# A change to a kernel

A Trainium2 kernel in raw Bass. Each change is traced through the code before it is run; then its result is given, and at the end why.

## The inputs

From the reference program:

~~~python
kernel_name = 'mk_flamingo_gated_d4_seqx_r4_675da3'
~~~

The reference program's inputs, by name, type and shape:

~~~text
x: float32 [8, 112, 512]
ctx_2048: float32 [8, 375, 512]
itok_BxS_0_1023: int32 [8, 112]
mask_BxSx4224_bf0: bool [8, 112, 1056]
g_xattn: float32 [4]
g_ffn: float32 [4]
L0_xattn_W_kvc: float32 [512, 128]
L0_xattn_W_dq: float32 [512, 192]
L0_xattn_W_uq: float32 [192, 2048]
L0_xattn_W_qr: float32 [192, 1024]
L0_xattn_W_uk: float32 [128, 2048]
L0_xattn_W_kr: float32 [128, 64]
L0_xattn_W_uv: float32 [128, 2048]
L0_xattn_W_o: float32 [2048, 512]
L0_ffn_wa: float32 [512, 16]
L0_ffn_rg: float32 [16, 512, 256]
L0_ffn_rgb: float32 [16, 256]
L0_ffn_rw1: float32 [16, 512, 256]
L0_ffn_rb1: float32 [16, 256]
L0_ffn_rw2: float32 [16, 256, 512]
L0_ffn_rb2: float32 [16, 512]
L0_ffn_sg: float32 [2, 512, 256]
L0_ffn_sgb: float32 [2, 256]
L0_ffn_sw1: float32 [2, 512, 256]
L0_ffn_sb1: float32 [2, 256]
L0_ffn_sw2: float32 [2, 256, 512]
L0_ffn_sb2: float32 [2, 512]
L1_xattn_Wq: float32 [512, 512]
L1_xattn_bq: float32 [512]
L1_xattn_Wk: float32 [512, 512]
L1_xattn_bk: float32 [512]
L1_xattn_Wv: float32 [512, 512]
L1_xattn_bv: float32 [512]
L1_xattn_Wo: float32 [512, 512]
L1_xattn_bo: float32 [512]
L1_ffn_gate_w: float32 [16, 512]
L1_ffn_w_gate: float32 [16, 512, 352]
L1_ffn_w_up: float32 [16, 512, 352]
L1_ffn_w_down: float32 [16, 352, 512]
L1_ffn_sw_gate: float32 [512, 704]
L1_ffn_sw_up: float32 [512, 704]
L1_ffn_sw_down: float32 [704, 512]
L2_xattn_decay: float32 []
L2_xattn_W_in: float32 [512, 512]
L2_xattn_b_in: float32 [512]
L2_xattn_W_out: float32 [512, 512]
L2_xattn_b_out: float32 [512]
L2_xattn_gamma: float32 [512]
L2_xattn_beta: float32 [512]
L2_ffn_gate_w: float32 [16, 512]
L2_ffn_w13: float32 [16, 704, 512]
L2_ffn_w2: float32 [16, 512, 352]
L2_ffn_sw13: float32 [1408, 512]
L2_ffn_sw2: float32 [512, 704]
L3_xattn_wq: float32 [512, 512]
L3_xattn_wk: float32 [512, 512]
L3_xattn_wv: float32 [512, 512]
L3_xattn_wo: float32 [512, 512]
L3_ffn_w1: float32 [1365, 512]
L3_ffn_w3: float32 [1365, 512]
L3_ffn_w2: float32 [512, 1365]
~~~

## The kernel

This version passes the check below. Parts that the changes do not touch are left out, as marked.

~~~python
from contextlib import ExitStack
import numpy as np
import concourse.bass as bass
from concourse import mybir
F32 = mybir.dt.float32
F32R = mybir.dt.float32r
I32 = mybir.dt.int32
U32 = mybir.dt.uint32
ALU = mybir.AluOpType
ACT = mybir.ActivationFunctionType
AX_X = mybir.AxisListType.X
B, TOK, D = 8, 112, 512
NT = B * TOK
HALF = NT // 2
KD = D // 128
P = 128
TILES = NT // P
HALF_TILES = TILES // 2
MOST_TILES = TILES - HALF_TILES
T = 375
# ... lines 21 to 32 left out
E = 16
CAP = 256
BLK = 128
# ... lines 36 to 43 left out
    of = []
# ... lines 45 to 53 left out
        def sb(name, shape, dt=F32):
            return ctx.enter_context(nc.sbuf_tensor(name, shape, dt))
        self.x = sb("x", [P, TILES, D])
        self.xn_buffer = sb("xn", [128, TILES, D])
        self.xn = self.xn_buffer[:, :, :]
        self.xnT = sb("xnT", [128, KD, NT])
        self.ident = sb("ident", [128, 128])
        self.ones = sb("ones", [128, 128])
        self.before = sb("before", [P, P])
        self.tanh_g = sb("tanh_g", [128, 8])
        self.raw_g = sb("raw_g", [128, 8])
        self.eps = sb("eps", [128, 1])
# ... lines 66 to 87 left out
        self.banks = ctx.enter_context(nc.psum_tensor("bank", [128, 8, 512], F32))
        self.bank = [self.banks[:, i, :] for i in range(8)]
        self.key_ids = sb("key_ids", [P, T])
        self.ids_i = sb("ids_i", [P, TILES], I32)
        self.stats = sb("stats", [P, TILES, 6])
        self.mv = sb("mv", [P, TILES, 2])
        self.sd = sb("sd", [P, TILES])
        self.rstd = sb("rstd", [P, TILES])
# ... lines 96 to 98 left out
        self.state_rows, self.gamma, self.beta = (
            ctx.enter_context(self.nc.sbuf_tensor(n, [rows, D], F32))
            for n, rows in (("state_rows", B), ("gamma", P), ("beta", P)))
        self.select = ctx.enter_context(self.nc.sbuf_tensor("select", [B, B, TOK], F32))
    def sems(self, stage, *names):
        own = [self.nc.alloc_semaphore(f"{stage}_{n}") for n in names]
        self.used += own
        return own
# ... lines 107 to 112 left out
        loaded, made, masked = s.sems("setup", "loaded", "made", "masked")
        iota_i = ctx.enter_context(nc.sbuf_tensor("iota_i", [P, T], I32))
        block = ctx.enter_context(nc.Block())
# ... lines 116 to 126 left out
        def _(act):
            act.wait_ge(loaded, 16 * 3)
            act.activation(s.tanh_g[:, :], s.raw_g[:, :], ACT.Tanh)
# ... lines 130 to 165 left out
    shape = [BLK, MAX_BLOCKS // CLEARS * D // BLK, BLK]
# ... lines 167 to 174 left out
        stats_done, mv_done, sd_done, rstd_done, norm_done, tr_done = s.sems(
            name, "stats_done", "mv_done", "sd_done", "rstd_done", "norm_done", "tr_done")
        copied = s.sems(name, "copied")[0]
        block = ctx.enter_context(nc.Block())
# ... lines 179 to 218 left out
class Measure:
    def __init__(self, s, stage):
        self.s = s
        self.stats_done, self.mv_done, self.sd_done = s.sems(stage, "measured", "aggregated", "early_sd_done")
    def stats(self, dve, b):
        s = self.s
        dve.bn_stats(s.stats[:, b, :], s.x[:, b, :]).then_inc(self.stats_done, 1)
    def aggregate(self, dve, b, count):
        s = self.s
        if count:
            dve.wait_ge(self.stats_done, count)
        dve.bn_aggr(s.mv[:, b, :], s.stats[:, b, :]).then_inc(self.mv_done, 1)
    def roots(self, act, before=0):
        s = self.s
        act.wait_ge(self.mv_done, before + TILES - 1)
        act.activation(s.sd[:, 0:TILES - 1], s.mv[:, 0:TILES - 1, 1], ACT.Sqrt, bias=s.eps[0:P, :]).then_inc(self.sd_done, 1)
    def inverses(self, dve):
        s = self.s
        dve.wait_ge(self.sd_done, 1)
        dve.reciprocal(s.rstd[:, 0:TILES - 1], s.sd[:, 0:TILES - 1])
def measured_layernorm_stage(nc, s, name, beside=None, gate_loaded=None, beside_pool=None):
    with ExitStack() as ctx:
        sd_done, rstd_done, norm_done, tr_done, copied, parts_done, parts_copied = s.sems(
            name, "sd_done", "rstd_done", "norm_done", "tr_done", "copied", "parts_done", "parts_copied")
        if gate_loaded:
            parts = ctx.enter_context(nc.sbuf_tensor(f"{name}_parts", [128, NT], F32))
        block = ctx.enter_context(nc.Block())
        @block.sync
        def _(sp):
            if beside:
                beside(sp)
        if beside_pool:
            @block.gpsimd
            def _(pool):
                beside_pool(pool)
# ... lines 254 to 267 left out
        def _(act):
            last = slice(TILES - 1, TILES)
            act.activation(s.sd[:, last], s.mv[:, last, 1], ACT.Sqrt, bias=s.eps[0:P, :]).then_inc(sd_done, 1)
            for b in range(TILES):
                act.wait_ge(tr_done, b + 1)
                act.activation(s.xnT[:, :, b * P:(b + 1) * P],
                               s.bank[b % 4][:, 0:KD * P].rearrange("p (k t) -> p k t", k=KD), ACT.Copy)\
                   .then_inc(copied, 1)
# ... lines 276 to 305 left out
def router_stage(nc, s, name, top_k, layer, softmax, eps, shared, ring, capacity=None):
    NB = most_blocks(top_k)
    width, func, biases = shared.width, shared.func, shared.biases
    chunks = chunks_of(width)
    FC = len(chunks)
    PIECES = 2 * FC
    with ExitStack() as ctx:
        def sb(n, shape, dt=F32):
            return ctx.enter_context(nc.sbuf_tensor(f"{name}_{n}", shape, dt))
# ... lines 315 to 320 left out
        wg, wu, wd = shared.w[0]
        acted = sb("acted", [128, 2, HALF])
        hT = sb("hT", [128, FC, NT])
# ... lines 324 to 336 left out
        shifted = sb("shifted", [P, TILES, E])
# ... lines 338 to 358 left out
        upto = sb("upto", [P, E])
# ... lines 360 to 371 left out
        block = ctx.enter_context(nc.Block())
# ... lines 373 to 641 left out
class Ring:
    def __init__(self, nc, ctx, s, name, dram, width, biases):
        def sb(n, shape, dt=F32):
            return ctx.enter_context(nc.sbuf_tensor(f"{name}_{n}", shape, dt))
        self.dram, self.width, self.biases = dram, width, biases
        self.wg = sb("wg", [128, 2, KD, width])
        self.wu = sb("wu", [128, 2, KD, width])
        self.wd = sb("wd", [128, 2, len(chunks_of(width)), D])
# ... lines 650 to 672 left out
class Shared:
    def __init__(self, nc, ctx, s, name, w_gate, w_up, w_down, width, func, biases=None):
        self.name, self.dram, self.width, self.func, self.biases = name, (w_gate, w_up, w_down), width, func, biases
        FC = len(chunks_of(width))
        self.w = [[ctx.enter_context(nc.sbuf_tensor(f"{name}_shared_{n}{i}", shape, F32))
                   for n, shape in (("g", [128, KD, width]), ("u", [128, KD, width]), ("d", [128, FC, D]))] for i in range(2)]
        self.loaded = s.sems(name, "shared0", "shared1")
        self.stored = s.sems(name, "stored0", "stored1")
# ... lines 681 to 698 left out
def pairs_less_one(eng, s, top_k):
    at = 3 * MAX_BLOCKS + E
    return eng.value_load(s.table[0:1, at:at + 1], min_val=1, max_val=most_blocks(top_k) // 2 - 1)
class StateRows:
    def __init__(self, nc, ctx, s, d):
# ... lines 704 to 711 stand in the diff
        self.b_out = sb("b_out", [B, D])
        self.b_in_sum = sb("b_in_sum", [128, KD])
        self.state = sb("state", [128, KD, B])
    def load(self, sp):
        s, d = self.s, self.d
        sp.dma_start(self.w_in[:, :, :], d["l2_w_inT"].rearrange("(k p) n -> p k n", p=128)).then_inc(self.w_in_loaded, 16)
        loads = ((self.b_in[:, :], d["l2_b_in"]),
                 (self.w_out[:, :, :], d["l2_w_outT"].rearrange("(k p) n -> p k n", p=128)),
                 (self.b_out[:, :], d["l2_b_out"].partition_broadcast(B)),
                 (s.gamma[:, :], d["l2_gamma"].partition_broadcast(P)),
                 (s.beta[:, :], d["l2_beta"].partition_broadcast(P)))
        for dst, src in loads:
# ... lines 724 to 739 stand in the diff
        s = self.s
# ... lines 741 to 747 stand in the diff
        dve.wait_ge(self.loaded, 5 * 16)
        dve.tensor_scalar(self.b_in_sum[:, :], self.b_in[:, :], s.coef_sum[:, :], None, ALU.mult)\
           .then_inc(self.state_copied, 1)
# ... lines 751 to 768 stand in the diff
        g_done, u_done, act_done, h_done, y_done, y_added, extra, combined, outputs_stored = s.sems(
            name, "g_done", "u_done", "act_done", "h_done", "y_done", "y_added", "extra", "combined", "outputs_stored")
        of = Measure(s, name)
        spare = sb("spare", [128, 1])
        gathered = s.sems(name, *[f"gathered{j}" for j in range(DEPTH)])
        wg, wu, wd = shared.w[1]
        acted = sb("acted", [128, 2, HALF])
        hT = sb("hT", [128, FC, NT])
        if biases:
# ... lines 778 to 783 stand in the diff
            if biases:
                sp.dma_start(bg[:, :], biases[0][:, E + 1, :]).then_inc(extra, 16)
                sp.dma_start(bu[:, :], biases[1][:, E + 1, :]).then_inc(extra, 16)
            if state:
                sp.wait_ge(outputs_stored, 1)
                state.load(sp)
# ... lines 790 to 797 stand in the diff
                                        bass.IndirectOffsetOnAxis(ap=s.slots[:, k, b:b + 1], axis=0))\
# ... lines 799 to 808 stand in the diff
                for weight, out, done in ((wg, s.bank[2 * (q % 2)], g_done), (wu, s.bank[2 * (q % 2) + 1], u_done)):
                    for k in range(KD):
# ... lines 811 to 830 stand in the diff
            for v in range(2):
                act.wait_ge(shared.stored[v], pairs * 16 + 17)
            act.copy(spare[:, :], s.ones[:, 0:1]).then_inc(outputs_stored, 1)
            if biases:
                act.wait_ge(extra, 32)
            for q in range(PIECES):
                f0, fn = chunks[q % FC]
                act.wait_ge(g_done, q + 1)
                if q >= 2:
# ... lines 840 to 868 stand in the diff
                up = s.bank[2 * (q % 2) + 1][0:fn, 0:HALF]
                if biases:
                    dve.scalar_tensor_tensor(out=out, in0=up, scalar=bu[0:fn, c:c + 1], in1=acted[0:fn, q % 2, :],
# ... lines 872 to 901 stand in the diff
    with ExitStack() as ctx:
        def sb(n, shape, dt=F32):
            return ctx.enter_context(nc.sbuf_tensor(f"{name}_{n}", shape, dt))
        (ids_copied, tx_done, xT_copied, g_done, u_done, act_done,
         h_done, th_done, hT_copied, y_done, y_copied) = s.sems(
            name, "ids_copied", "tx_done", "xT_copied", "g_done",
            "u_done", "act_done", "h_done", "th_done", "hT_copied", "y_done", "y_copied")
        g_biased, u_biased = s.sems(name, "g_biased", "u_biased")
        w_loaded, d_loaded, xg_loaded, stored = ring.w_loaded, ring.d_loaded, ring.xg_loaded, shared.stored
        wg, wu, wd, bias_rows = ring.wg, ring.wu, ring.wd, ring.bias_rows
# ... lines 912 to 918 left out
        hT = sb("hT", [128, 2, FC, BLK])
        y = sb("y", [BLK, 2, D])
        bank_g, bank_u, bank_x, bank_h, bank_y = s.bank[0:2], s.bank[2:4], s.bank[4], s.bank[5], s.bank[6:8]
        block = ctx.enter_context(nc.Block())
# ... lines 923 to 956 left out
        def _(pe):
# ... lines 958 to 967 left out
            def look_up(n):
                return (pe.value_load(s.table[0:1, bass.ds(n, 1)], min_val=0, max_val=1),
                        [pe.value_load(s.table[0:1, bass.ds(n + (w + 1) * MAX_BLOCKS, 1)], min_val=1,
                                       max_val=1 + load_inc(layer) * E // 2) for w in range(2)])
# ... lines 972 to 983 left out
            def turn_h(n, v, m):
                pe.wait_ge(h_done, n + 3)
# ... lines 986 to 989 left out
            def down(n, v, m, entry):
# ... lines 991 to 995 left out
                for c, (f0, fn) in enumerate(chunks):
                    mm = pe.matmul(bank_y[v][:, :], hT[0:fn, v, c, :],
                                   wd[0:fn, bass.ds(at, 1), c, :].rearrange("p o f -> p (o f)"),
                                   start=(c == 0), stop=(c == FC - 1))
                mm.then_inc(y_done, 1)
            def first():
# ... lines 1002 to 1018 stand in the diff
        @block.scalar
        def _(act):
            act.sem_inc(xT_copied, 1)
            act.sem_inc(stored[0], 1)
# ... lines 1023 to 1028 left out
            def hidden(n, v, m):
                act.wait_ge(g_done if bias_rows is None else g_biased, n + 1)
                act.wait_ge(h_done, n + 1)
                gate = bank_g[v][:, 0:width] if bias_rows is None else biased_g[:, v, :]
                act.activation(acted[:, v, :], gate, func).then_inc(act_done, 1)
# ... lines 1034 to 1044 left out
            def last(n, v, m):
# ... lines 1046 to 1050 left out
        def _(dve):
# ... lines 1052 to 1061 left out
            def product(n, v, m):
# ... lines 1063 to 1076 left out
            def copy_hT(n, v, m):
                dve.wait_ge(th_done, n + 3)
                dve.wait_ge(y_done, n + 1)
                whole, rest = width // 128, width % 128
# ... lines 1081 to 1091 left out
            def last(n, v, m):
# ... lines 1093 to 1097 left out
def routed_ffn(nc, s, d, layer, top_k, width, func, softmax, eps, capacity=None, then_recurrence=False):
    dram = tuple(d[f"l{layer}_{n}"] for n in ("wg", "wu", "wd"))
    biases = tuple(d[f"l{layer}_{n}"] for n in ("bg", "bu", "bd")) if layer == 0 else None
    bias_rows = d["l0_bias_rows"] if layer == 0 else None
    with ExitStack() as own:
        shared = Shared(nc, own, s, f"f{layer}", *dram, width, func, biases)
        with ExitStack() as of_ring:
            gate_loaded = s.sems(f"r{layer}", "gate_loaded")[0]
# ... lines 1106 to 1110 left out
            measured_layernorm_stage(nc, s, f"ln{2 * layer + 1}", beside=loads, gate_loaded=gate_loaded)
            router_stage(nc, s, f"r{layer}", top_k, layer, softmax, eps, shared, ring, capacity)
            routed_blocks_stage(nc, s, f"f{layer}b", layer, top_k, ring, shared, width, func)
        if then_recurrence:
            s.recurrence_vectors(own)
# ... lines 1116 to 1122 stand in the diff
            return ctx.enter_context(nc.sbuf_tensor(f"l2s_{n}", shape, F32))
        self.s = s
        self.loaded, self.exp_done, self.step, self.summed = s.sems("l2s", "loaded", "exp_done", "step", "summed")
        self.decay = sb("decay", [128, 1])
        self.decay_exp = sb("decay_exp", [128, 1])
# ... lines 1128 to 1131 left out
        self.weighted = sb("weighted", [128, 2, T])
    def load(self, sp, d):
        sp.dma_start(self.decay[:, :], d["l2_decay"].partition_broadcast(128)).then_inc(self.loaded, 16)
    def exponential(self, act):
        act.wait_ge(self.loaded, 16)
        act.activation(self.decay_exp[:, :], self.decay[:, :], ACT.Exp, scale=-1.0).then_inc(self.exp_done, 1)
# ... lines 1138 to 1159 left out
class ProjectWeights:
    def __init__(self, nc, ctx, s):
        def sb(n, shape, dt=F32):
            return ctx.enter_context(nc.sbuf_tensor(f"l0w_{n}", shape, dt))
        self.loaded = s.sems("l0w", "loaded")[0]
# ... lines 1165 to 1175 left out
def latent_project_stage(nc, s, d, a, w):
    with ExitStack() as ctx:
        def sb(n, shape, dt=F32):
            return ctx.enter_context(nc.sbuf_tensor(f"l0p_{n}", shape, dt))
# ... lines 1180 to 1184 left out
        w_kvc, w_kr, w_dq, ids_i, loaded = w.kvc, w.kr, w.dq, w.ids, w.loaded
# ... lines 1186 to 1189 left out
        block = ctx.enter_context(nc.Block())
        @block.sync
        def _(sp):
            sums.load(sp, d)
            a.load_weights(sp, d, 0)
            clear_scratch(sp, s)
# ... lines 1196 to 1282 left out
        def sb(n, shape, dt=F32):
            return ctx.enter_context(nc.sbuf_tensor(f"l0a_{n}", shape, dt))
# ... lines 1285 to 1288 left out
        of = Measure(s, "l0a")
        w_uq, w_uk, w_uv, w_o, w_qr0, w_qr1, loaded = a.w_uq, a.w_uk, a.w_uv, a.w_o, a.w_qr0, a.w_qr1, a.w_loaded
# ... lines 1291 to 1305 left out
        block = ctx.enter_context(nc.Block())
# ... lines 1307 to 1317 left out
        def _(sp):
            with sp.Fori(1, NG) as g:
                sp.wait_ge(w_done, g * W_DONE - W_DONE + 2 + GH)
                a.load_weights(sp, d, g)
# ... lines 1322 to 1506 left out
            def add(g, i):
                dve.wait_ge(y_done, g * TILES + i + 1)
                dve.wait_ge(y_added, 1 + g * TILES + i)
                dve.scalar_tensor_tensor(out=s.x[:, i, :], in0=s.bank[7][:, :],
                                         scalar=s.tanh_g[:, 0:1], in1=s.x[:, i, :],
                                         op0=ALU.mult, op1=ALU.add).then_inc(y_added, 1)
            def measure(g, b):
                dve.wait_ge(y_added, 1 + g * TILES + b + 1)
                dve.memset(spare[:, :], 0.0)
                of.stats(dve, b)
            def aggregate(g, b):
                dve.wait_ge(of.stats_done, g * TILES + b + 1)
                dve.memset(spare[:, :], 0.0)
                of.aggregate(dve, b, 0)
# ... lines 1521 to 1542 left out
        def sb(n, shape):
            return ctx.enter_context(nc.sbuf_tensor(f"l1w_{n}", shape, F32))
# ... lines 1545 to 1563 left out
def heads_attention_stage(nc, s, d, w):
    N = NG * B
    VB = 128
    with ExitStack() as ctx:
        def sb(n, shape, dt=F32):
            return ctx.enter_context(nc.sbuf_tensor(f"l1a_{n}", shape, dt))
# ... lines 1570 to 1574 left out
        of = Measure(s, "l1a")
# ... lines 1576 to 1589 left out
        block = ctx.enter_context(nc.Block())
# ... lines 1591 to 1618 left out
        def _(pool):
            pool.wait_ge(const, 64)
            pool.tensor_scalar(b_o[:, :], b_o[:, :], s.tanh_g[:, 1:2], None, ALU.mult).then_inc(o_added, 1)
            pool.wait_ge(o_added, 1)
            for b in range(TILES):
                pool.tensor_tensor(s.x[:, b, :], s.x[:, b, :], b_o[:, :], ALU.add).then_inc(o_added, 1)
# ... lines 1625 to 1724 left out
        def _(act):
# ... lines 1726 to 1743 left out
            def divide(i, j):
                act.wait_ge(inv_done, i + 1)
                act.activation(p[:, i % 2, j, :], p[:, i % 2, j, :], ACT.Copy,
                               scale=inv[:, i % 2, j:j + 1]).then_inc(p_done, 1)
# ... lines 1748 to 1773 left out
        def _(dve):
# ... lines 1775 to 1800 left out
            def add(i):
# ... lines 1802 to 1805 left out
                dve.wait_ge(y_done, m + 1)
                if m >= TILES:
                    dve.wait_ge(y_added, m - TILES + 1)
                else:
                    dve.wait_ge(o_added, t + 2)
                dve.scalar_tensor_tensor(out=s.x[:, t, :], in0=s.bank[7][:, :],
                                         scalar=s.tanh_g[:, 1:2], in1=s.x[:, t, :],
                                         op0=ALU.mult, op1=ALU.add).then_inc(y_added, 1)
                if i >= (NG - 1) * B:
                    dve.wait_ge(y_added, m + 1)
                    of.stats(dve, t)
                    of.aggregate(dve, t, t + 1)
            for i in range(N + 1):
# ... lines 1819 to 1823 left out
                if i < N:
                    invert(i)
                    add_value_bias(i)
                if i:
# ... lines 1828 to 1920 stand in the diff
        self.matrices = [ctx.enter_context(nc.sbuf_tensor(f"l3w_{n}", [128, KD, D], F32)) for n in "qkvo"]
    def load(self, sp, d):
        for dst, n, loaded in zip(self.matrices, "qkvo", self.loaded):
            sp.dma_start(dst[:, :, :], d[f"l3_w_{n}T"].rearrange("(k p) n -> p k n", p=128)).then_inc(loaded, 16)
def cache_attention_stage(nc, s, d, w, t):
    with ExitStack() as ctx:
        def sb(n, shape, dt=F32):
            return ctx.enter_context(nc.sbuf_tensor(f"l3a_{n}", shape, dt))
        (v_loaded0, v_loaded1, qk_done, qk_copied, vn_done, vn_copied, s_done, max_done, shift, e_done,
         inv_done, p_done, pt_done, pt_copied, zt_done, zt_copied, y_done, y_added) = s.sems(
# ... lines 1931 to 1933 left out
        of = Measure(s, "l3a")
# ... lines 1935 to 1952 left out
        block = ctx.enter_context(nc.Block())
# ... lines 1954 to 2118 left out
class Below:
    def __init__(self, nc, ctx, s, t):
        self.t = t
        self.done, self.tern_done = s.sems("f3", "below_done", "tern_done")
        self.rows = ctx.enter_context(nc.sbuf_tensor("f3_below", [128, 2, D], F32))
# ... lines 2124 to 2132 left out
def ternary_ffn_stage(nc, s, d, t, less):
    UNIT = 3
# ... lines 2135 to 2137 left out
    PIECES = 2 * L3_CHUNKS
    with ExitStack() as ctx:
        def sb(n, shape, dt=F32):
            return ctx.enter_context(nc.sbuf_tensor(f"f3_{n}", shape, dt))
        xhi_done, xlo_done, g_done, u_done, act_done, h_done, hi_done, lo_done, y_done, y_added = s.sems(
            "f3", "xhi_done", "xlo_done", "g_done", "u_done", "act_done", "h_done", "hi_done",
            "lo_done", "y_done", "y_added")
# ... lines 2145 to 2149 left out
        hT = sb("hT", [128, 2, 2, UNIT, NT], F32R)
        block = ctx.enter_context(nc.Block())
# ... lines 2152 to 2154 left out
        def _(sp):
            for c in range(RAWS, L3_CHUNKS):
                sp.wait_ge(tern_done, 3 * (c - RAWS + 1))
                t.load(sp, d, c)
        @block.gpsimd
        def _(pool):
            for i in range(2, 3 * L3_CHUNKS):
                less.make(pool, i)
# ... lines 2163 to 2247 left out
            def add(u):
                for b in range(TILES):
                    dve.wait_ge(y_done, u * TILES + b + 1)
                    if u:
                        dve.wait_ge(y_added, (u - 1) * TILES + b + 1)
                    dve.scalar_tensor_tensor(out=s.x[:, b, :], in0=s.bank[4 + (u * TILES + b) % 4][0:P, :],
                                             scalar=t.output_scale[0:P, :], in1=s.x[:, b, :],
                                             op0=ALU.mult, op1=ALU.add).then_inc(y_added, 1)
# ... lines 2256 to 2272 left out
        block = ctx.enter_context(nc.Block())
        @block.sync
        def _(sp):
            sp.dma_start(out.rearrange("b t d -> (b t) d").rearrange("(n p) d -> p n d", p=P), s.x[:, :, :]).then_inc(stored, 16)
            sp.wait_ge(stored, 16)
class Latent:
    def __init__(self, nc, ctx, s):
        def sb(name, shape):
            return ctx.enter_context(nc.sbuf_tensor(f"l0_{name}", shape, F32))
# ... lines 2282 to 2307 left out
    def __init__(self, nc, ctx):
        def sb(name, shape):
            return ctx.enter_context(nc.sbuf_tensor(f"l3_{name}", shape, F32))
        self.magnitudes = sb("magnitudes", [128, 3, L3_CHUNKS])
        self.total = sb("total", [128, 3])
        self.scale = sb("scale", [128, 3])
        self.half = sb("half", [128, 6])
        self.output_scale = sb("output_scale", [128, 1])
    def raws(self, nc, ctx, s):
        self.raw = ctx.enter_context(nc.sbuf_tensor("l3_raw", [128, RAWS, 3, D], F32))
        self.loaded = s.sems("l3", *[f"raw_loaded{j}" for j in range(RAWS)])
# ... lines 2319 to 2429 left out
def kernel(**inputs):
# ... lines 2431 to 2434 left out
    dram = {k[3:]: nc.dram_tensor(k, v.shape, mybir.dt.from_np(v.dtype), kind="ExternalInput").ap()
# ... lines 2436 to 2439 left out
~~~

## The check

Each version is built for the chip and then run in the instruction-level simulator with its race detector on. The run must end, and the outputs must be finite and agree with the reference within bounds. A version can fail by a data race, a semaphore race, a deadlock, NaN or inf, wrong values, a read of memory that it has not written, or a refusal by the build. The simulator fills memory that was never written with NaN and refuses most reads of bytes that still belong to an earlier tile.

## Change 1, to the kernel above

~~~diff
--- before.py
+++ after.py
@@ -704,8 +704,8 @@
         def sb(n, shape):
             return ctx.enter_context(nc.sbuf_tensor(f"l2a_{n}", shape, F32))
         self.s, self.d = s, d
-        self.w_in_loaded, self.loaded, self.state_done, self.state_copied, self.rows_done, self.rows_copied = s.sems(
-            "l2a", "w_in_loaded", "loaded", "state_done", "state_copied", "rows_done", "rows_copied")
+        self.w_in_loaded, self.loaded, self.state_done, self.state_copied, self.rows_done, self.rows_copied, self.prepared = s.sems(
+            "l2a", "w_in_loaded", "loaded", "state_done", "state_copied", "rows_done", "rows_copied", "prepared")
         self.w_in = sb("w_in", [128, KD, D])
         self.w_out = sb("w_out", [128, KD, D])
         self.b_in = sb("b_in", [128, KD])
@@ -724,16 +724,16 @@
             sp.dma_start(dst, src).then_inc(self.loaded, 16)
     def prepare(self, pool):
         s = self.s
-        pool.tensor_copy(s.select[:, :, :], s.ident[0:B, 0:B].unsqueeze(2).to_broadcast([B, B, TOK]))
+        pool.tensor_copy(s.select[:, :, :], s.ident[0:B, 0:B].unsqueeze(2).to_broadcast([B, B, TOK])).then_inc(self.prepared, 1)
         pool.wait_ge(self.loaded, 5 * 16)
         for vector in (s.beta, s.gamma):
-            pool.tensor_scalar(vector[:, :], vector[:, :], s.tanh_g[0:P, 2:3], None, ALU.mult)
+            pool.tensor_scalar(vector[:, :], vector[:, :], s.tanh_g[0:P, 2:3], None, ALU.mult).then_inc(self.prepared, 1)
     def state_product(self, pe):
         s = self.s
         pe.wait_ge(self.w_in_loaded, 16)
         for m in range(KD):
             for k in range(KD):
-                mm = pe.matmul(s.bank[4][:, m * B:(m + 1) * B], self.w_in[:, k, m * 128:(m + 1) * 128],
+                mm = pe.matmul(s.bank[7][:, m * B:(m + 1) * B], self.w_in[:, k, m * 128:(m + 1) * 128],
                                s.ctx_sums[:, k, :], start=(k == 0), stop=(k == KD - 1))
         mm.then_inc(self.state_done, 1)
     def rows_product(self, pe):
@@ -741,7 +741,7 @@
         pe.wait_ge(self.loaded, 5 * 16)
         pe.wait_ge(self.state_copied, KD + 1)
         for k in range(KD):
-            mm = pe.matmul(s.bank[5][0:B, :], self.state[:, k, :], self.w_out[:, k, :], start=(k == 0), stop=(k == KD - 1))
+            mm = pe.matmul(s.bank[7][0:B, :], self.state[:, k, :], self.w_out[:, k, :], start=(k == 0), stop=(k == KD - 1))
         mm.then_inc(self.rows_done, 1)
     def copy_state(self, dve):
         s = self.s
@@ -751,18 +751,21 @@
         dve.wait_ge(self.state_copied, 1)
         dve.wait_ge(self.state_done, 1)
         for m in range(KD):
-            dve.tensor_scalar(self.state[:, m, :], s.bank[4][:, m * B:(m + 1) * B], self.b_in_sum[:, m:m + 1], 1.0 / T,
+            dve.tensor_scalar(self.state[:, m, :], s.bank[7][:, m * B:(m + 1) * B], self.b_in_sum[:, m:m + 1], 1.0 / T,
                               ALU.add, ALU.mult).then_inc(self.state_copied, 1)
     def copy_rows(self, dve):
         s = self.s
         dve.wait_ge(self.rows_done, 1)
-        dve.tensor_tensor(s.state_rows[:, :], s.bank[5][0:B, :], self.b_out[:, :], ALU.add).then_inc(self.rows_copied, 1)
+        dve.tensor_tensor(s.state_rows[:, :], s.bank[7][0:B, :], self.b_out[:, :], ALU.add).then_inc(self.rows_copied, 1)
 def combine_stage(nc, s, name, shared, layer, top_k, d=None):
     width, func, biases = shared.width, shared.func, shared.biases
     chunks = chunks_of(width)
     FC = len(chunks)
     PIECES = 2 * FC
     DEPTH = 8
+    BANKS = 3 if d else 4
+    gathers = [(k, b) for tiles in (range(HALF_TILES), range(HALF_TILES, TILES)) for k in range(top_k) for b in tiles]
+    last_of = {b: j for j, (k, b) in enumerate(gathers)}
     with ExitStack() as ctx:
         def sb(n, shape, dt=F32):
             return ctx.enter_context(nc.sbuf_tensor(f"{name}_{n}", shape, dt))
@@ -778,6 +781,7 @@
             bg, bu = sb("bg", [128, FC]), sb("bu", [128, FC])
         rows = sb("rows", [P, DEPTH, D])
         state = StateRows(nc, ctx, s, d) if d else None
+        recurrence = Recurrence(nc, ctx, s, of) if d else None
         block = ctx.enter_context(nc.Block())
         @block.sync
         def _(sp):
@@ -790,8 +794,7 @@
         @block.gpsimd
         def _(pool):
             pool.wait_ge(outputs_stored, 1)
-            for j in range(top_k * TILES):
-                k, b = j // TILES, j % TILES
+            for j, (k, b) in enumerate(gathers):
                 if j >= DEPTH:
                     pool.wait_ge(combined, j - DEPTH + 1)
                 pool.indirect_dma_start(rows[:, j % DEPTH, :], None, s.slot_rows,
@@ -799,10 +802,12 @@
                     .then_inc(gathered[j % DEPTH], 16)
             if state:
                 state.prepare(pool)
+                pool.wait_ge(state.prepared, 3)
+                recurrence.shift_and_weigh(pool)
         @block.tensor
         def _(pe):
             pe.wait_ge(shared.loaded[1], 16 * 4)
-            for q in range(PIECES):
+            def piece(q):
                 half, (f0, fn) = q // FC, chunks[q % FC]
                 if q >= 2:
                     pe.wait_ge(h_done, q - 1)
@@ -811,20 +816,37 @@
                         mm = pe.matmul(out[0:fn, 0:HALF], weight[:, k, f0:f0 + fn],
                                        s.xnT[:, k, half * HALF:(half + 1) * HALF], start=(k == 0), stop=(k == KD - 1))
                     mm.then_inc(done, 1)
+            def product(b):
+                pe.wait_ge(h_done, FC if b < HALF_TILES else PIECES)
+                if b >= BANKS:
+                    pe.wait_ge(y_added, b - BANKS + 1)
+                for c, (f0, fn) in enumerate(chunks):
+                    mm = pe.matmul(s.bank[4 + b % BANKS][0:P, :], hT[0:fn, c, b * P:(b + 1) * P], wd[0:fn, c, :],
+                                   start=(c == 0), stop=(c == FC - 1))
+                mm.then_inc(y_done, 1)
+            for q in range(FC + 1):
+                piece(q)
                 if state and q == 2:
                     state.state_product(pe)
+            for b in range(HALF_TILES):
+                product(b)
+            for q in range(FC + 1, PIECES):
+                piece(q)
                 if state and q == 4:
                     state.rows_product(pe)
             if state:
+                pe.wait_ge(state.prepared, 1)
                 pe.wait_ge(state.rows_copied, 1)
-            for b in range(TILES):
-                pe.wait_ge(h_done, FC if b < HALF_TILES else 2 * FC)
-                if b >= 4:
-                    pe.wait_ge(y_added, b - 3)
-                for c, (f0, fn) in enumerate(chunks):
-                    mm = pe.matmul(s.bank[4 + b % 4][0:P, :], hT[0:fn, c, b * P:(b + 1) * P], wd[0:fn, c, :],
-                                   start=(c == 0), stop=(c == FC - 1))
-                mm.then_inc(y_done, 1)
+                pe.wait_ge(h_done, PIECES - 1)
+                recurrence.spread_row(pe, 0)
+                recurrence.spread_row(pe, 1)
+            for b in range(HALF_TILES, TILES):
+                product(b)
+                if state and b < HALF_TILES + 2:
+                    recurrence.spread_row(pe, b - 1)
+            if state:
+                for b in range(HALF_TILES + 1, TILES):
+                    recurrence.spread_row(pe, b)
         @block.scalar
         def _(act):
             pairs = pairs_less_one(act, s, top_k)
@@ -840,29 +862,42 @@
                     act.wait_ge(h_done, q - 1)
                 kind = dict(bias=bg[0:fn, q % FC:q % FC + 1]) if biases else {}
                 act.activation(acted[0:fn, q % 2, :], s.bank[2 * (q % 2)][0:fn, 0:HALF], func, **kind).then_inc(act_done, 1)
-            of.roots(act)
+            if recurrence:
+                recurrence.scale(act)
+            else:
+                of.roots(act)
         @block.vector
         def _(dve):
-            added = [0]
-            def combine_some(upto, own=0):
-                if own:
-                    dve.wait_ge(y_added, own)
-                for j in range(added[0], min(upto, top_k * TILES)):
-                    k, b = j // TILES, j % TILES
+            added, own, measured = [0], [0], [0]
+            def share(pieces, products):
+                columns = 2 * KD * HALF * pieces + FC * D * products
+                return min(len(gathers), len(gathers) * columns //
+                           (2 * KD * HALF * PIECES + FC * D * (HALF_TILES if state else TILES)))
+            def combine_some(upto):
+                for j in range(added[0], upto):
+                    k, b = gathers[j]
                     dve.wait_ge(gathered[j % DEPTH], 16 * (j // DEPTH + 1))
-                    if j >= TILES:
-                        dve.wait_ge(combined, j - TILES + 1)
+                    group = HALF_TILES if b < HALF_TILES else MOST_TILES
+                    if k:
+                        dve.wait_ge(combined, j - group + 1)
+                    if b < own[0]:
+                        dve.wait_ge(y_added, b + 1)
                     dve.scalar_tensor_tensor(out=s.x[:, b, :], in0=rows[:, j % DEPTH, :],
                                              scalar=s.weights[:, b, k:k + 1], in1=s.x[:, b, :],
                                              op0=ALU.mult, op1=ALU.add).then_inc(combined, 1)
                     added[0] += 1
-            if biases:
-                dve.wait_ge(extra, 32)
-            combine_some(2)
-            for q in range(PIECES):
+                    measure()
+            def measure():
+                b = measured[0]
+                while b < own[0] and last_of[b] < added[0]:
+                    dve.wait_ge(combined, last_of[b] + 1)
+                    dve.wait_ge(y_added, b + 1)
+                    of.stats(dve, b)
+                    of.aggregate(dve, b, b + 1)
+                    b += 1
+                measured[0] = b
+            def hidden(q):
                 half, c, (f0, fn) = q // FC, q % FC, chunks[q % FC]
-                if state and q == 5:
-                    state.copy_rows(dve)
                 dve.wait_ge(u_done, q + 1)
                 dve.wait_ge(act_done, q + 1)
                 out = hT[0:fn, c, half * HALF:(half + 1) * HALF]
@@ -872,30 +907,135 @@
                                              op0=ALU.add, op1=ALU.mult).then_inc(h_done, 1)
                 else:
                     dve.tensor_tensor(out, up, acted[0:fn, q % 2, :], ALU.mult).then_inc(h_done, 1)
+            def add(b):
+                dve.wait_ge(y_done, b + 1)
+                dve.wait_ge(combined, added[0])
+                dve.scalar_tensor_tensor(out=s.x[:, b, :], in0=s.bank[4 + b % BANKS][0:P, :],
+                                         scalar=s.tanh_g[0:P, 4 + layer:5 + layer], in1=s.x[:, b, :],
+                                         op0=ALU.mult, op1=ALU.add).then_inc(y_added, 1)
+                own[0] += 1
+                measure()
+            if biases:
+                dve.wait_ge(extra, 32)
+            for q in range(FC + 1):
+                hidden(q)
                 if state and q == 3:
                     state.copy_state(dve)
-                combine_some(2 + 4 * (q + 1))
-            measured = [0]
-            def measure(own):
-                ready = min(own, added[0] - (top_k - 1) * TILES)
-                tiles = range(measured[0], ready)
-                for b in tiles:
-                    dve.wait_ge(combined, (top_k - 1) * TILES + b + 1)
-                    dve.wait_ge(y_added, b + 1)
-                    of.stats(dve, b)
-                for b in tiles:
-                    of.aggregate(dve, b, b + 1)
-                measured[0] = max(measured[0], ready)
-            rest = top_k * TILES - added[0]
-            for b in range(TILES):
-                dve.wait_ge(y_done, b + 1)
-                dve.wait_ge(combined, added[0])
-                dve.scalar_tensor_tensor(out=s.x[:, b, :], in0=s.bank[4 + b % 4][0:P, :],
-                                         scalar=s.tanh_g[0:P, 4 + layer:5 + layer], in1=s.x[:, b, :],
-                                         op0=ALU.mult, op1=ALU.add).then_inc(y_added, 1)
-                combine_some(top_k * TILES - rest + (b + 1) * rest // TILES, own=b + 1)
-                measure(b + 1)
+                combine_some(share(q + 1, 0))
+            for b in range(HALF_TILES):
+                add(b)
+                combine_some(share(FC + 1, b + 1))
+            for q in range(FC + 1, PIECES):
+                hidden(q)
+                if state and q == 4:
+                    state.copy_rows(dve)
+                combine_some(share(q + 1, HALF_TILES))
+            if recurrence:
+                recurrence.add_and_measure(dve, add)
+                return
+            for b in range(HALF_TILES, TILES):
+                add(b)
+                combine_some(share(PIECES, b + 1))
             of.inverses(dve)
+class Recurrence:
+    GROUPS = (slice(0, 3), slice(3, 5), slice(5, 7))
+    def __init__(self, nc, ctx, s, of_x):
+        def sb(n, shape):
+            return ctx.enter_context(nc.sbuf_tensor(f"l2r_{n}", shape, F32))
+        self.s, self.of_x, self.of = s, of_x, Measure(s, "l2r")
+        (self.beta_added, self.spread, self.own_sd_done, self.own_rstd_done, self.x_scaled, self.x_normed, self.row_added,
+         self.stats_done, self.mv_done, self.sd_done, self.rstd_done, self.shifted, self.normed, self.weighted,
+         self.finished) = s.sems(
+            "l2r", "beta_added", "spread", "own_sd_done", "own_rstd_done", "x_scaled", "x_normed", "row_added",
+            "stats_done", "mv_done", "sd_done", "rstd_done", "shifted", "normed", "weighted", "finished")
+        self.shift = sb("shift", [P, TILES])
+        self.own_shift = sb("own_shift", [P, TILES])
+        self.own_sd = sb("own_sd", [P, TILES])
+        self.rstd = sb("rstd", [P, TILES])
+        self.mv = sb("mv", [P, TILES, 2])
+    def spread_row(self, pe, b):
+        s = self.s
+        if b >= 4:
+            pe.wait_ge(self.row_added, b - 3)
+        select = s.select[:, :, :].rearrange("r b t -> r (b t)")
+        pe.matmul(s.bank[b % 4][0:P, :], select[:, b * P:(b + 1) * P], s.state_rows[:, :], start=True, stop=True)\
+          .then_inc(self.spread, 1)
+    def shift_and_weigh(self, pool):
+        s = self.s
+        for n in range(TILES + 3):
+            if n < TILES:
+                pool.wait_ge(self.x_normed, n + 1)
+                pool.tensor_tensor(s.x[:, n, :], s.x[:, n, :], s.beta[:, :], ALU.add).then_inc(self.beta_added, 1)
+            if n >= 3:
+                b = n - 3
+                pool.wait_ge(self.normed, b + 1)
+                pool.tensor_tensor(s.xn[:, b, :], s.xn[:, b, :], s.gamma[:, :], ALU.mult).then_inc(self.weighted, 1)
+    def own_root(self, act, group):
+        s, of = self.s, self.GROUPS[group]
+        act.wait_ge(self.of_x.mv_done, of.stop)
+        act.activation(self.own_sd[:, of], s.mv[:, of, 1], ACT.Sqrt, bias=s.eps[0:P, :]).then_inc(self.own_sd_done, 1)
+    def own_inverse(self, dve, group):
+        s, of = self.s, self.GROUPS[group]
+        dve.wait_ge(self.own_sd_done, group + 1)
+        dve.reciprocal(s.rstd[:, of], self.own_sd[:, of]).then_inc(self.own_rstd_done, 1)
+        dve.wait_ge(self.own_rstd_done, group + 1)
+        dve.scalar_tensor_tensor(out=self.own_shift[:, of], in0=s.mv[:, of, 0], scalar=-1.0, in1=s.rstd[:, of],
+                                 op0=ALU.mult, op1=ALU.mult).then_inc(self.x_scaled, 1)
+    def scale(self, act):
+        s = self.s
+        self.own_root(act, 0)
+        for n in range(TILES + 3):
+            if n < TILES:
+                act.wait_ge(self.x_scaled, 1 if n < 3 else 2 if n < 5 else 3)
+                act.activation(s.xn[:, n, :], s.x[:, n, :], ACT.Identity, bias=self.own_shift[:, n:n + 1],
+                               scale=s.rstd[:, n:n + 1]).then_inc(self.x_normed, 1)
+            if n in (2, 4):
+                self.own_root(act, n // 2)
+            if 2 <= n < TILES + 2:
+                b = n - 2
+                act.wait_ge(self.mv_done, b + 1)
+                act.activation(s.sd[:, b:b + 1], self.mv[:, b, 1:2], ACT.Sqrt, bias=s.eps[0:P, :]).then_inc(self.sd_done, 1)
+            if n >= 3:
+                b = n - 3
+                act.wait_ge(self.shifted, b + 1)
+                act.activation(s.xn[:, b, :], s.xn[:, b, :], ACT.Identity, bias=self.shift[:, b:b + 1],
+                               scale=self.rstd[:, b:b + 1]).then_inc(self.normed, 1)
+        self.of.roots(act)
+    def add_and_measure(self, dve, add_product):
+        s, of = self.s, self.of
+        self.own_inverse(dve, 0)
+        for n in range(TILES + 5):
+            if n < TILES:
+                dve.wait_ge(self.x_normed, n + 1)
+                dve.wait_ge(self.spread, n + 1)
+                dve.tensor_tensor(s.xn[:, n, :], s.xn[:, n, :], s.bank[n % 4][0:P, :], ALU.add).then_inc(self.row_added, 1)
+            if n in (2, 4):
+                self.own_inverse(dve, n // 2)
+            if 2 <= n < TILES + 2:
+                b = n - 2
+                dve.wait_ge(self.sd_done, b + 1)
+                dve.reciprocal(self.rstd[:, b:b + 1], s.sd[:, b:b + 1]).then_inc(self.rstd_done, 1)
+                dve.wait_ge(self.rstd_done, b + 1)
+                dve.scalar_tensor_tensor(out=self.shift[:, b:b + 1], in0=self.mv[:, b, 0:1], scalar=-1.0,
+                                         in1=self.rstd[:, b:b + 1], op0=ALU.mult, op1=ALU.mult).then_inc(self.shifted, 1)
+            if n >= 5:
+                b = n - 5
+                dve.wait_ge(self.weighted, b + 1)
+                dve.wait_ge(self.beta_added, b + 1)
+                dve.tensor_tensor(s.x[:, b, :], s.x[:, b, :], s.xn[:, b, :], ALU.add).then_inc(self.finished, 1)
+            if n < TILES:
+                dve.wait_ge(self.row_added, n + 1)
+                dve.bn_stats(s.stats[:, n, :], s.xn[:, n, :]).then_inc(self.stats_done, 1)
+                dve.wait_ge(self.stats_done, n + 1)
+                dve.bn_aggr(self.mv[:, n, :], s.stats[:, n, :]).then_inc(self.mv_done, 1)
+            if n < MOST_TILES:
+                add_product(HALF_TILES + n)
+            if n >= 5:
+                b = n - 5
+                dve.wait_ge(self.finished, b + 1)
+                of.stats(dve, b)
+                of.aggregate(dve, b, b + 1)
+        of.inverses(dve)
 def routed_blocks_stage(nc, s, name, layer, top_k, ring, shared, width, func):
     chunks = chunks_of(width)
     FC = len(chunks)
@@ -1002,17 +1142,23 @@
                 turn_x(0, 0, 0)
                 gate_up(0, 0, 0, look_up(0))
                 turn_x(1, 1, 0)
+            of_odd = []
             def step(n, v, m):
-                now, before = look_up(n), look_up(n - 1)
+                now = look_up(n)
                 turn_h(n - 1, 1 - v, m)
                 gate_up(n, v, m, now)
                 turn_x(n + 1, 1 - v, m + v)
+                if v:
+                    of_odd.append(now)
+                    before = look_up(n - 1)
+                else:
+                    before = of_odd.pop()
                 down(n - 1, 1 - v, m, before)
             def last(n, v, m):
-                now, before = look_up(n), look_up(n - 1)
+                now = look_up(n)
                 turn_h(n - 1, 1 - v, m)
                 gate_up(n, v, m, now)
-                down(n - 1, 1 - v, m, before)
+                down(n - 1, 1 - v, m, look_up(n - 1))
                 turn_h(n, v, m)
                 down(n, v, m, now)
             over_blocks(pe, first, step, last)
@@ -1116,7 +1262,6 @@
         combine_stage(nc, s, f"f{layer}c", shared, layer, top_k, d if then_recurrence else None)
         if then_recurrence:
             s.clear_semaphores()
-            recurrence_stage(nc, s)
 class DecayedSums:
     def __init__(self, nc, ctx, s):
         def sb(n, shape):
@@ -1828,93 +1973,6 @@
                     copy_mix(i - 1)
             add(N - 1)
             of.inverses(dve)
-def recurrence_stage(nc, s):
-    with ExitStack() as ctx:
-        def sb(n, shape):
-            return ctx.enter_context(nc.sbuf_tensor(f"l2r_{n}", shape, F32))
-        (beta_added, spread, x_scaled, x_normed, row_added, stats_done, mv_done, sd_done, rstd_done,
-         shifted, normed, weighted, finished) = s.sems(
-            "l2r", "beta_added", "spread", "x_scaled", "x_normed", "row_added", "stats_done",
-            "mv_done", "sd_done", "rstd_done", "shifted", "normed", "weighted", "finished")
-        of = Measure(s, "l2r")
-        shift = sb("shift", [P, TILES])
-        own_shift = sb("own_shift", [P, TILES])
-        rstd = sb("rstd", [P, TILES])
-        mv = sb("mv", [P, TILES, 2])
-        block = ctx.enter_context(nc.Block())
-        @block.gpsimd
-        def _(pool):
-            for n in range(TILES + 3):
-                if n < TILES:
-                    pool.wait_ge(x_normed, n + 1)
-                    pool.tensor_tensor(s.x[:, n, :], s.x[:, n, :], s.beta[:, :], ALU.add).then_inc(beta_added, 1)
-                if n >= 3:
-                    b = n - 3
-                    pool.wait_ge(normed, b + 1)
-                    pool.tensor_tensor(s.xn[:, b, :], s.xn[:, b, :], s.gamma[:, :], ALU.mult).then_inc(weighted, 1)
-        @block.tensor
-        def _(pe):
-            select = s.select[:, :, :].rearrange("r b t -> r (b t)")
-            for b in range(TILES):
-                if b >= 4:
-                    pe.wait_ge(row_added, b - 3)
-                pe.matmul(s.bank[b % 4][0:P, :], select[:, b * P:(b + 1) * P], s.state_rows[:, :], start=True, stop=True)\
-                  .then_inc(spread, 1)
-        @block.scalar
-        def _(act):
-            last = slice(TILES - 1, TILES)
-            act.activation(s.sd[:, last], s.mv[:, last, 1], ACT.Sqrt, bias=s.eps[0:P, :]).then_inc(sd_done, 1)
-            act.wait_ge(x_scaled, 3)
-            for n in range(TILES + 3):
-                if n < TILES:
-                    act.activation(s.xn[:, n, :], s.x[:, n, :], ACT.Identity, bias=own_shift[:, n:n + 1],
-                                   scale=s.rstd[:, n:n + 1]).then_inc(x_normed, 1)
-                if 2 <= n < TILES + 2:
-                    b = n - 2
-                    act.wait_ge(mv_done, b + 1)
-                    act.activation(s.sd[:, b:b + 1], mv[:, b, 1:2], ACT.Sqrt, bias=s.eps[0:P, :]).then_inc(sd_done, 1)
-                if n >= 3:
-                    b = n - 3
-                    act.wait_ge(shifted, b + 1)
-                    act.activation(s.xn[:, b, :], s.xn[:, b, :], ACT.Identity, bias=shift[:, b:b + 1],
-                                   scale=rstd[:, b:b + 1]).then_inc(normed, 1)
-            of.roots(act)
-        @block.vector
-        def _(dve):
-            last = slice(TILES - 1, TILES)
-            dve.wait_ge(sd_done, 1)
-            dve.reciprocal(s.rstd[:, last], s.sd[:, last]).then_inc(x_scaled, 1)
-            dve.wait_ge(x_scaled, 1)
-            dve.scalar_tensor_tensor(out=own_shift[:, :], in0=s.mv[:, :, 0], scalar=-1.0, in1=s.rstd[:, :],
-                                     op0=ALU.mult, op1=ALU.mult).then_inc(x_scaled, 2)
-            for n in range(TILES + 5):
-                if n < TILES:
-                    dve.wait_ge(x_normed, n + 1)
-                    dve.wait_ge(spread, n + 1)
-                    dve.tensor_tensor(s.xn[:, n, :], s.xn[:, n, :], s.bank[n % 4][0:P, :], ALU.add).then_inc(row_added, 1)
-                if 2 <= n < TILES + 2:
-                    b = n - 2
-                    dve.wait_ge(sd_done, b + 2)
-                    dve.reciprocal(rstd[:, b:b + 1], s.sd[:, b:b + 1]).then_inc(rstd_done, 1)
-                    dve.wait_ge(rstd_done, b + 1)
-                    dve.scalar_tensor_tensor(out=shift[:, b:b + 1], in0=mv[:, b, 0:1], scalar=-1.0,
-                                             in1=rstd[:, b:b + 1], op0=ALU.mult, op1=ALU.mult).then_inc(shifted, 1)
-                if n >= 5:
-                    b = n - 5
-                    dve.wait_ge(weighted, b + 1)
-                    dve.wait_ge(beta_added, b + 1)
-                    dve.tensor_tensor(s.x[:, b, :], s.x[:, b, :], s.xn[:, b, :], ALU.add).then_inc(finished, 1)
-                if n < TILES:
-                    dve.wait_ge(row_added, n + 1)
-                    dve.bn_stats(s.stats[:, n, :], s.xn[:, n, :]).then_inc(stats_done, 1)
-                    dve.wait_ge(stats_done, n + 1)
-                    dve.bn_aggr(mv[:, n, :], s.stats[:, n, :]).then_inc(mv_done, 1)
-                if n >= 5:
-                    b = n - 5
-                    dve.wait_ge(finished, b + 1)
-                    of.stats(dve, b)
-                    of.aggregate(dve, b, b + 1)
-            of.inverses(dve)
 class CacheWeights:
     def __init__(self, nc, ctx, s):
         self.loaded = s.sems("l3w", *[f"{n}_loaded" for n in "qkvo"])
~~~

### Trace

1. Hunks in order.
- StateRows: new semaphore `prepared`, incremented by the three Pool ops of `prepare`; `state_product`, `rows_product`, `copy_state` and `copy_rows` move from banks 4 and 5 to bank 7.
- combine_stage set-up: `BANKS` 3 or 4, `gathers`, `last_of`, a `Recurrence` object.
- Pool: gathers by half, then `shift_and_weigh`.
- PE: pieces 0..FC, products 0..2, the other pieces, then spread rows mixed with products 3..6.
- ACT: `recurrence.scale` or `of.roots`.
- DVE: new `share`, `combine_some`, `measure`, `hidden`, `add`.
- `Recurrence`: the old stage as methods, roots in groups 0:3, 3:5, 5:7.
- routed_blocks_stage: `step` keeps the odd lookup in `of_odd`.
- The separate recurrence stage and its Block are removed.

2. Constants: TILES 7, HALF_TILES 3, MOST_TILES 4, HALF 448, KD 4. FC depends on `chunks_of(width)`, left out. The old `if state and q == 5` had to run for `rows_copied`, so FC is at least 3. With FC 3 the ranges are q=0..3 and q=4,5, and `q == 2`, `q == 3`, `q == 4` fall where needed. With FC 4, `q == 4` would sit in the first range and `rows_product` would vanish. The printed lines do not show the width; FC 3 is the value the placement fits.

3. Bank 7. Do the state products, the rows and the ordinary products collide? With `d`, products use 4 + b%3, hence 4, 5, 6, and pieces use 0..3. `rows_product` waits `state_copied` at KD+1 = 5, one `b_in_sum` plus four reads of bank 7. `copy_rows` waits `rows_done`. Nothing writes bank 7 after that. The four state groups run one after another, so the `start` rule on has_written bits from the Trainium skill's PSUM page does no harm.

4. Product banks. b=3 reuses bank 4 after `y_added >= 1`; b=4 needs 2, b=5 needs 3, b=6 needs 4. Each threshold names the add that read the same bank. Without `d`, BANKS is 4 and b=4 waits 1. Products 0..2 read hT columns 0..383 after `h_done >= FC`, while half 1 writes from 448. Product 3 reads 384..511 and waits PIECES.

5. Spread banks. Row 0 writes bank 0 and row 1 bank 1, last held by piece 4. `pe.wait_ge(h_done, PIECES - 1)` is 5, so hidden(4), which itself waited `act_done` 5, is done and both have been read. Row 2 follows product(3), which waited 6, so banks 2 and 3 are free of piece 5. Product 4 precedes row 3; rows 4, 5, 6 wait `row_added` 1, 2, 3. Seven rows are issued, each once.

6. Gathers. For the first half, j = k*3+b; for the second the group is 4. `combined, j - group + 1` names the preceding k of the same tile. Slot reuse at j>=8 waits `combined, j - 7`, so one gather per slot semaphore is in flight. The Trainium skill's DMA page warns of two DMAs sharing a semaphore; here the slot wait excludes that. If the tile was already added to, `y_added, b + 1` orders the accumulation; `add` waits `combined, added[0]` for the reverse.

7. Does every gather get combined? `share(PIECES, 3)` with state has numerator equal to the denominator times the count, giving `len(gathers)`. Without state `share(PIECES, 7)` does the same. `measure` then covers tiles 0..2 with state, since own is 3, and all seven otherwise; the last tile is reached either through add(6) or the last combine. `of.roots` needs 6 and gets them.

8. Deadlock before the recurrence. PE: piece 4, `rows_product` (state_copied 5), piece 5 (h_done 4), prepared, rows_copied. DVE: hidden(3), copy_state, add 0..2, hidden(4), copy_rows, combines, hidden(5), combines. copy_state needs `state_done`, issued after piece 2, and `loaded`, which SP starts after `outputs_stored`. Pool reaches `prepare` once the last gather has its slot, which depends only on DVE combines. hidden(5) needs piece 5, which lies before the `prepared` wait. No cycle.

9. `prepared`. Threshold 1 frees PE to read `select`; the three increments come from Pool in queue order, and each Q7 is FIFO while completion needs all eight (the Trainium skill's GPSIMD page). The first to land is therefore the copy. Pool itself waits 3 before using beta and gamma.

10. Recurrence trips.
- n=0: ACT own_root(0) needs mv_done 3, available by step 7; DVE inverse gives x_scaled 1; ACT tile 0; DVE add of row 0, stats; add(3) needs product(3), issued after rows 0 and 1.
- n=1: add(4) gives mv_done 5.
- n=2: ACT tile 2, own_root(1) needs 5, own sd 2; DVE needs x_normed 3 and spread 3, then inverse gives x_scaled 2. ACT then takes the sqrt of tile 0.
- n=3: add(6) follows add(5) at n=2, so mv_done reaches 7.
- n=4: own_root(2) needs 7; DVE has already needed x_normed 5, issued earlier on ACT, and spread 5, with row_added 1 long met.
- n=5: ACT uses x_scaled 3; DVE needs weighted 1, which Pool issues at its n=3 after x_normed 4 and normed 1.
- n=11: b=6 finishes. No cycle.

11. Shared buffers now used by two measures. s.stats[:,3] is read by bn_aggr at n=0 and rewritten by bn_stats at n=3: ACT waited of_x.mv_done 5 and DVE waited `own_sd_done` 2 at n=2. Tiles 5 and 6 go through `own_sd_done` 3 at n=4. The later rewrite at n=b+5 goes through sd_done b+1. s.mv is rewritten from n=5, after own_shift was read and passed through x_scaled to x_normed. s.sd is separate from the new `own_sd`, so early column writes do not meet.

12. s.x. ACT reads tile n only after x_scaled of its group, which follows that tile's stats; Pool adds beta after x_normed n+1; DVE's add_product touches 3..6 before their group is released. s.xn is not read by the pieces, which use s.xnT. Whether another name aliases xn is in left-out code. `sd_done` starts at zero now that the last-tile root is gone, and `b + 2` became `b + 1` accordingly.

13. Lookups. A v=0 step pops what the preceding v=1 step pushed; n is then the odd n plus one. `over_blocks` is left out; the calls `turn_x(1, 1, 0)` and `m + v` fit an odd step followed by an even step in each pair. At most six looked-up values are live, as before.

14. Space grows by about 170 bytes a partition. More semaphores live together (19 from the moved stage and its Measure, less those unchanged by the move, plus `prepared`), and the count in that interval cannot be formed.

15. Forecast: a pass. The riskiest new access is the spread into banks 0 and 1 beside piece 5, closed by `pe.wait_ge(h_done, PIECES - 1)`. What remains open is the unseen width, a possible alias of `xn`, the semaphore total and the order in `over_blocks`.

Verdict before the run: it passes the check (chance of passing: 86 in 100).

### Result

The version passed the check. It also gave the right result on a Trainium2 chip.

## Why change 1 passed

A near version failed with a data race:

~~~text
RaceCondition: Single-core race (core 0)
READ(select) without proper synchronization with prior op WRITE(select) which is Pool instruction #274, but this READ is only synchronized with Pool instructions through #245.
Prior Instruction I-9428 :  PL TensorCopy out=[dt.float32@select_set:[[896, 8], [1, 896]]] in=[dt.float32@ident_set:[[128, 8], [1, 8], [0, 112]]] 
Current Instruction I-9552 :  PE Matmult wait:S[f1c_h_done]>=5 out=[dt.float32@bank_set:[[4096, 128], [1, 512]]] in=[dt.float32@state_rows_set:[[512, 8], [1, 512]], dt.float32@select_set:[[896, 8], [1, 128]]] start_tensor_calc=True stop_tensor_calc=True tile_size=(32, 128) tile_position=(0, 0)  update:S[l2r_spread]++1
~~~

From that version to this one:

~~~diff
--- before.py
+++ after.py
@@ -705,6 +705,6 @@
             return ctx.enter_context(nc.sbuf_tensor(f"l2a_{n}", shape, F32))
         self.s, self.d = s, d
-        self.w_in_loaded, self.loaded, self.state_done, self.state_copied, self.rows_done, self.rows_copied = s.sems(
-            "l2a", "w_in_loaded", "loaded", "state_done", "state_copied", "rows_done", "rows_copied")
+        self.w_in_loaded, self.loaded, self.state_done, self.state_copied, self.rows_done, self.rows_copied, self.prepared = s.sems(
+            "l2a", "w_in_loaded", "loaded", "state_done", "state_copied", "rows_done", "rows_copied", "prepared")
         self.w_in = sb("w_in", [128, KD, D])
         self.w_out = sb("w_out", [128, KD, D])
@@ -725,8 +725,8 @@
     def prepare(self, pool):
         s = self.s
-        pool.tensor_copy(s.select[:, :, :], s.ident[0:B, 0:B].unsqueeze(2).to_broadcast([B, B, TOK]))
+        pool.tensor_copy(s.select[:, :, :], s.ident[0:B, 0:B].unsqueeze(2).to_broadcast([B, B, TOK])).then_inc(self.prepared, 1)
         pool.wait_ge(self.loaded, 5 * 16)
         for vector in (s.beta, s.gamma):
-            pool.tensor_scalar(vector[:, :], vector[:, :], s.tanh_g[0:P, 2:3], None, ALU.mult)
+            pool.tensor_scalar(vector[:, :], vector[:, :], s.tanh_g[0:P, 2:3], None, ALU.mult).then_inc(self.prepared, 1)
     def state_product(self, pe):
         s = self.s
@@ -803,4 +803,5 @@
             if state:
                 state.prepare(pool)
+                pool.wait_ge(state.prepared, 3)
                 recurrence.shift_and_weigh(pool)
         @block.tensor
@@ -835,4 +836,5 @@
                     state.rows_product(pe)
             if state:
+                pe.wait_ge(state.prepared, 1)
                 pe.wait_ge(state.rows_copied, 1)
                 pe.wait_ge(h_done, PIECES - 1)
~~~

The easiest place to break is the first `spread_row`. `select` is written by Pool in `prepare` and read by PE as the matmul's stationary operand. In the kernel before the change the reader stood in `recurrence_stage`, which opened its own `nc.Block()` after `combine_stage`, so the stage boundary separated the copy from the read. The change puts both into one block, where engines run independently and only semaphores order them.

In the passing version the copy carries `.then_inc(self.prepared, 1)`, and PE executes `pe.wait_ge(state.prepared, 1)` before `spread_row(pe, 0)`. The copy is the first of three increments from Pool's in-order queue, so a count of 1 means it has completed.

The near version lacks that increment and wait. Its message names the pair: Pool TensorCopy I-9428 writes `select` as Pool instruction #274, and PE Matmult I-9552 reads it while synchronized with Pool only through #245. The matmul's printed wait is `f1c_h_done` at 5. That wait orders hidden pieces on DVE and frees banks 0 and 1; it says nothing of a copy that Pool issues after its last gather. `rows_copied` follows DVE and PE work, not that copy.

The deciding rule, that engines synchronise only through semaphores, is from the Trainium skill's architecture page; the message confirms it. The near version was not run on a chip.

The trace in hindsight. The forecast was right. Step 9 decided it: it ties `select` to `prepared` at 1. The last step, however, ranked the bank reuse beside piece 5 as riskiest, whereas the near version failed on `select`.

Step 14 is false: "19 from the moved stage and its Measure". `Recurrence` allocates 15 and its `Measure` 3, so 18; `prepared` makes 19.

Step 2 guessed FC 3; the message's `h_done` wait at 5 equals `PIECES - 1`, so PIECES is 6 and FC is 3. Step 13 rested on the left-out `over_blocks`, and steps 12 and 14 left an alias of `xn` and the semaphore total open. The pass settles these for the check, and the right result on the chip supports the same build.

To carry over. When a stage with its own block is merged into the block before it, list each buffer that the earlier part prepared on one engine and the later part reads on another, and find a semaphore incremented by that write or by a later compute instruction of the same engine; a wait on a third engine's progress, such as `h_done`, does not cover it unless that engine had itself waited for the write.
